# A change to a kernel

A Trainium2 kernel in Tile for eight cores. Each change is traced through the code before it is run; then its result is given, and at the end why.

## The inputs

From the reference program:

~~~python
kernel_name = 'mk_seq_postln_d1_jaxref_r8_615207'
_drawn_inputs = setup_float32
def setup_float32(seed: int=0):
    np.random.seed(seed)
    _w = jnp.asarray
    def _L0_attn_setup():
        import jax, jax.numpy as jnp
        import numpy as np
        from jax import lax
        D_MODEL = 128
        N_HEADS = 8
        D_HEAD = 64
        D_INNER = N_HEADS * D_HEAD
        B, T = (4, 512)
        LN_EPS = 1e-05
        NORM_EPS = 1e-12
        key = jax.random.key(0)
        ks = jax.random.split(key, 6)
        s_proj = (2.0 / (D_MODEL + D_INNER)) ** 0.5
        x = jax.random.normal(ks[0], (B, T, D_MODEL), jnp.float32)
        Wq = jax.random.normal(ks[1], (D_MODEL, D_INNER), jnp.float32) * s_proj
        Wk = jax.random.normal(ks[2], (D_MODEL, D_INNER), jnp.float32) * s_proj
        Wv = jax.random.normal(ks[3], (D_MODEL, D_INNER), jnp.float32) * s_proj
        Wa = jax.random.normal(ks[4], (D_MODEL, D_INNER), jnp.float32) * s_proj
        ba = jnp.full((D_INNER,), 3.0, jnp.float32)
        Wo = jax.random.normal(ks[5], (D_INNER, D_MODEL), jnp.float32) * s_proj
        gamma = jnp.ones((D_MODEL,), jnp.float32)
        beta = jnp.zeros((D_MODEL,), jnp.float32)
        return {'x': x, 'Wq': Wq, 'Wk': Wk, 'Wv': Wv, 'Wa': Wa, 'ba': ba, 'Wo': Wo, 'gamma': gamma, 'beta': beta}
    _L0_attn_in = _L0_attn_setup()
    def _L0_ffn_setup():
        import jax, jax.numpy as jnp
        import numpy as np
        H = 128
        F = 512
        E = 8
        K = 2
        B, S = (2, 128)
        key = jax.random.key(0)
        k0, k1, k2, k3, k4 = jax.random.split(key, 5)
        s = 0.02
        x = jax.random.normal(k0, (B, S, H), dtype=jnp.float32)
        Wr = jax.random.normal(k1, (E, H), dtype=jnp.float32) * s
        W1 = jax.random.normal(k2, (E, H, F), dtype=jnp.float32) * s
        W3 = jax.random.normal(k3, (E, H, F), dtype=jnp.float32) * s
        W2 = jax.random.normal(k4, (E, F, H), dtype=jnp.float32) * s
        return {'x': x, 'Wr': Wr, 'W1': W1, 'W2': W2, 'W3': W3}
    _L0_ffn_in = _L0_ffn_setup()
    _d = {'L0_attn_x': _L0_attn_in['x'], 'L0_attn_Wq': _L0_attn_in['Wq'], 'L0_attn_Wk': _L0_attn_in['Wk'], 'L0_attn_Wv': _L0_attn_in['Wv'], 'L0_attn_Wa': _L0_attn_in['Wa'], 'L0_attn_ba': _L0_attn_in['ba'], 'L0_attn_Wo': _L0_attn_in['Wo'], 'L0_attn_gamma': _L0_attn_in['gamma'], 'L0_attn_beta': _L0_attn_in['beta'], 'L0_ffn_Wr': _L0_ffn_in['Wr'], 'L0_ffn_W1': _L0_ffn_in['W1'], 'L0_ffn_W2': _L0_ffn_in['W2'], 'L0_ffn_W3': _L0_ffn_in['W3']}
    _x0 = _d['L0_attn_x']
    _d['L0_attn_x'] = jax.random.normal(jax.random.fold_in(jax.random.key(0), 1), (16, 256, 128), dtype=_x0.dtype)
    del _x0
    return _d
def setup_float32(seed=0):
    import zlib
    import numpy as np
    out = dict(_drawn_inputs(seed))
    spreads = {'L0_attn_ba': (3.0, 0.2), 'L0_attn_gamma': (1.0, 0.2), 'L0_attn_beta': (0.0, 0.1)}
    factors = {'L0_ffn_Wr': 7.781, 'L0_ffn_W1': 6.858, 'L0_ffn_W2': 6.834, 'L0_ffn_W3': 6.823}
    for name, (base, spread) in spreads.items():
        noise = np.random.default_rng([zlib.crc32(name.encode()), seed]).standard_normal(out[name].shape)
        drawn = base * np.exp(spread * noise) if base else spread * noise
        out[name] = jnp.asarray(drawn.astype(out[name].dtype))
    for name, factor in factors.items():
        out[name] = (out[name] * factor).astype(out[name].dtype)
    return out
def setup_inputs():
    return {k: jnp.asarray(v).astype(jnp.bfloat16) for k, v in setup_float32(0).items()}
~~~

## The kernel

This version passes the check below.

~~~python
import numpy as np
import concourse.bass as bass
import concourse.tile as tile
from concourse import mybir
F32 = mybir.dt.float32
F32R = mybir.dt.float32r
F16 = mybir.dt.float16
BF = mybir.dt.bfloat16
ALU = mybir.AluOpType
ACTF = mybir.ActivationFunctionType
LN2 = 0.6931471805599453
def input_shard_spec():
    return {"L0_attn_x": (("core_a", "core_b", "hbm"), None, None)}
def _consts():
    p = np.arange(128)[:, None]
    f = np.arange(128)[None, :]
    ident = (p == f).astype(np.float32)
    cmask = (f >= p).astype(np.float32)
    m0 = -(p > f).astype(np.float32)
    m1 = (p <= f).astype(np.float32)
    row0 = np.broadcast_to(p == 0, (128, 128)).astype(np.float32)
    hind = np.stack([(p[:, 0] < 64), (p[:, 0] >= 64)], axis=1).astype(np.float32)
    return np.concatenate([ident, row0, m0, m1, cmask, hind], axis=1)
class _Op:
    __slots__ = ("eng", "cost", "fn", "deps", "new", "use", "prio", "end", "succ", "pad")
class _Plan:
    LAT = {("PE", "PE"): 0.0, ("PE", "ACT"): 0.19, ("PE", "DVE"): 0.19, ("POOL", "POOL"): 0.1}
    def __init__(self):
        self.ops, self.users = [], {}
    def add(self, eng, cost, fn, *deps, new=(), use=(), base=0.0, pad=None):
        o = _Op()
        o.eng, o.cost, o.fn, o.new, o.use, o.prio, o.pad = eng, cost, fn, list(new), list(use), base, pad
        o.deps = [d for d in deps if d is not None]
        o.end, o.succ = None, []
        for d in o.deps:
            d.succ.append(o)
        for t in o.new + o.use:
            self.users.setdefault(t, []).append(o)
        self.ops.append(o)
        return o
    def order(self, nbanks, slack=0.12, start=0.0):
        for o in reversed(self.ops):
            o.prio = o.cost + max([o.prio] + [q.prio + 0.12 for q in o.succ])
        free = {"PE": start, "ACT": start, "DVE": start, "POOL": start}
        bank_at = [0.0] * nbanks
        holder = [None] * nbanks
        where, todo, out = {}, list(self.ops), []
        while todo:
            for k in range(nbanks):
                t = holder[k]
                if t is not None and all(u.end is not None for u in self.users[t]):
                    bank_at[k], holder[k] = max(u.end for u in self.users[t]) + 0.12, None
            avail = sorted((bank_at[k], k) for k in range(nbanks) if holder[k] is None)
            cand = []
            for o in todo:
                if any(d.end is None for d in o.deps):
                    continue
                late = o.pad is not None and o.pad[0] == "h"
                ok = [a for a in avail if late or a[1] != nbanks - 1]
                if len(o.new) > len(ok):
                    continue
                est = max([free[o.eng]] + [d.end + self.LAT.get((d.eng, o.eng), 0.14) for d in o.deps])
                if o.new:
                    est = max(est, ok[len(o.new) - 1][0])
                cand.append((est, o, ok))
            best = {}
            for est, o, _ in cand:
                best[o.eng] = min(best.get(o.eng, 1e9), est)
            eng = min(best, key=best.get)
            est, o, ok = max((c for c in cand if c[1].eng == eng and c[0] <= best[eng] + slack), key=lambda c: (c[1].prio, -c[0]))
            gap = est - free[eng]
            for n, t in enumerate(o.new):
                k = ok[n][1]
                where[t], holder[k] = k, t
            free[eng] = o.end = est + o.cost
            todo.remove(o)
            out.append((est, len(out), o, gap))
        out.sort(key=lambda r: (r[0], r[1]))
        return out, where
def kernel(tc, ins, outs):
    nc = tc.nc
    out = outs[0]
    x = ins["L0_attn_x"]
    V, S, G, T, Y = nc.vector, nc.scalar, nc.gpsimd, nc.tensor, nc.sync
    c16n = _consts()
    import ml_dtypes
    c16d = nc.inline_tensor(c16n.astype(ml_dtypes.bfloat16))
    with (
        tc.sbuf_pool(name="const", bufs=1) as cp,
        tc.sbuf_pool(name="work", bufs=1) as wp,
        tc.sbuf_pool(name="rot", bufs=6) as rp,
        tc.psum_pool(name="ps", bufs=1) as pp,
    ):
        xt = wp.tile([128, 4, 128], BF, name="xt")
        for b in range(2):
            Y.dma_start(out=xt[:, 2 * b:2 * b + 2, :], in_=x[b, :, :].rearrange("(p c) d -> p c d", c=2))
        c16 = cp.tile([128, 642], BF, name="c16")
        S.dma_start(out=c16[:], in_=c16d[:, :])
        gb = cp.tile([128, 2], BF, name="gb")
        Y.dma_start(out=gb[:, 0:1], in_=ins["L0_attn_gamma"][:].rearrange("(p o) -> p o", o=1))
        Y.dma_start(out=gb[:, 1:2], in_=ins["L0_attn_beta"][:].rearrange("(p o) -> p o", o=1))
        ba = cp.tile([128, 512], BF, name="ba")
        V.memset(ba[:].bitcast(mybir.dt.uint32), 0)
        Y.dma_start(out=ba[0:1, :], in_=ins["L0_attn_ba"][:].rearrange("(o f) -> o f", o=1))
        wr = cp.tile([8, 128], BF, name="wr")
        Y.dma_start(out=wr[:], in_=ins["L0_ffn_Wr"][:, :])
        wts = {}
        for n in ("Wa", "Wk", "Wv", "Wq"):
            wts[n] = cp.tile([128, 512], F32R, name=n)
            G.dma_start(out=wts[n][:], in_=ins["L0_attn_" + n][:, :])
        wa, wk, wq, wv = (wts[n] for n in ("Wa", "Wk", "Wq", "Wv"))
        wo = cp.tile([128, 4, 128], F32R, name="wo")
        last = G.dma_start(out=wo[:], in_=ins["L0_attn_Wo"][:, :].rearrange("(i p) d -> p i d", p=128))
        w1 = cp.tile([128, 8, 512], BF, name="w1")
        w3 = cp.tile([128, 8, 512], BF, name="w3")
        w2 = cp.tile([128, 8, 4, 128], BF, name="w2")
        with tc.issue_after(last.ins):
            for h in range(2):
                e2 = slice(4 * h, 4 * h + 4)
                G.dma_start(out=w1[:, e2, :], in_=ins["L0_ffn_W1"][e2, :, :].rearrange("e p f -> p e f"))
                G.dma_start(out=w3[:, e2, :], in_=ins["L0_ffn_W3"][e2, :, :].rearrange("e p f -> p e f"))
                G.dma_start(out=w2[:, e2, :, :], in_=ins["L0_ffn_W2"][e2, :, :].rearrange("e (p c) d -> p e c d", c=4))
        identb, row0 = c16[:, 0:128], c16[:, 128:256]
        cmask = c16[:, 512:640]
        hind = c16[:, 640:642]
        idf = cp.tile([128, 128], F32, name="idf")
        V.tensor_copy(idf[:], identb)
        identf = idf[:]
        eps = cp.tile([128, 1], F32, name="eps")
        V.memset(eps[:], 1e-5)
        c8 = cp.tile([128, 1], F32, name="c8")
        V.memset(c8[:], 8.0 * LN2)
        zt = cp.tile([128, 512], BF, name="zt")
        V.memset(zt[:].bitcast(mybir.dt.uint32), 0)
        mcum = cp.tile([128, 2, 128], F16, name="mcum")
        V.tensor_copy(mcum[:].rearrange("p a b -> p (a b)"), c16[:, 256:512])
        gbf = cp.tile([128, 2], F32, name="gbf")
        V.tensor_copy(gbf[:], gb[:])
        wrT = cp.tile([128, 8], BF, name="wrT")
        id16 = cp.tile([128, 128], F16, name="id16")
        V.tensor_copy(id16[:], identb)
        vz = []
        for b in range(2):
            t = wp.tile([128, 2, 4, 4, 64], F32R, name=f"vz{b}")
            (V if b == 0 else G).memset(t[:, :, :, 1:3, :].bitcast(F32), 0.0)
            vz.append(t)
        every = wp.tile([128, 2, 8, 256], BF, name="every")
        mine = [wp.tile([128, 256], BF, name=f"mine{b}") for b in range(2)]
        plan = _Plan()
        add = plan.add
        ps, sb = {}, {}
        PE, ACT, DVE, POOL = "PE", "ACT", "DVE", "POOL"
        def tile(name, shape, dt=F32, pool=None):
            sb[name] = (pool or wp).tile(shape, dt, name=name)
            return sb[name]
        def pv(name, n, pat=None, **k):
            ap = ps[name][:, 0:n]
            return ap.rearrange(pat, **k) if pat else ap
        cm = cmask.rearrange("p (o f) -> p o f", o=1).broadcast_to([128, 2, 128])
        expset = []
        def newton(y, v, t, src, dep, eng, e, cost):
            d = add(eng, cost, lambda: e.tensor_scalar(v[:], src, 1e-5, None, ALU.add), dep)
            d = add(eng, cost, lambda: e.tensor_scalar(y[:].bitcast(mybir.dt.int32), v[:].bitcast(mybir.dt.int32), -0.5, 1597463007.0, ALU.mult, ALU.add), d)
            for _ in range(3):
                d = add(eng, cost, lambda: e.tensor_tensor(t[:], y[:], y[:], ALU.mult), d)
                d = add(eng, cost, lambda: e.tensor_tensor(t[:], t[:], v[:], ALU.mult), d)
                d = add(eng, cost, lambda: e.tensor_scalar(t[:], t[:], -0.5, 1.5, ALU.mult, ALU.add), d)
                d = add(eng, cost, lambda: e.tensor_tensor(y[:], y[:], t[:], ALU.mult), d)
            return d
        def stats(tag, src, dep, how, use=()):
            st, mv, rs = tile("st" + tag, [128, 2, 6]), tile("mv" + tag, [128, 2, 2]), tile("rs" + tag, [128, 2])
            ag = []
            for j in range(2):
                d = add(DVE, 0.2, lambda j=j: V.bn_stats(st[:, j, :], src(j)), dep, use=use)
                ag.append(add(DVE, 0.08, lambda j=j: V.bn_aggr(mv[:, j, :], st[:, j, :]), d))
            if how == "pool":
                nv, nt = tile("nv" + tag, [128, 2]), tile("nt" + tag, [128, 2])
                a = add(POOL, 0.05, lambda: None, *ag)
                return mv, rs, newton(rs, nv, nt, mv[:, :, 1], a, POOL, G, 0.2)
            d = add(ACT, 0.19, lambda: S.activation(rs[:], mv[:, :, 1], ACTF.Ln, bias=eps[:]), *ag, how)
            d = add(ACT, 0.1, lambda: S.activation(rs[:], rs[:], ACTF.Exp, scale=-0.5), d)
            return mv, rs, d
        R = [dict() for _ in range(2)]
        tab6 = add(ACT, 1.28, lambda: S.preload_act_table_set("natural_log_exp_and_others"))
        def attention(b):
            r = R[b]
            x_b = xt[:, 2 * b:2 * b + 2, :]
            mv, rs, d = stats(f"a{b}", lambda j: x_b[:, j, :], None, tab6)
            expset.append(d)
            xh = tile(f"xh{b}", [128, 2, 128])
            xhT, xnT = f"xhT{b}", tile(f"xnT{b}", [128, 256], F32R)
            tr = []
            for j in range(2):
                q = add(DVE, 0.26, lambda j=j: V.tensor_scalar(xh[:, j, :], x_b[:, j, :], mv[:, j, 0:1], rs[:, j:j + 1], ALU.subtract, ALU.mult), d)
                tr.append(add(PE, 0.15, lambda j=j: T.transpose(pv(xhT, 256)[:, 128 * j:128 * (j + 1)], xh[:, j, :], identf), q,
                              new=[xhT] if j == 0 else [], use=[xhT] if j else []))
            xn = add(DVE, 0.45, lambda: V.tensor_scalar(xnT[:].rearrange("p (q j) -> p j q", j=2), pv(xhT, 256, "p (j q) -> p j q", j=2),
                                                        gbf[:, 0:1], gbf[:, 1:2], ALU.mult, ALU.add), *tr, use=[xhT])
            sp = tile(f"sp{b}", [128, 2, 512], F16)
            spd = []
            for j in range(2):
                zt_ = f"z{b}{j}"
                u = tile(f"u{b}{j}", [128, 512])
                def zmm(j=j, zt_=zt_):
                    T.matmul(pv(zt_, 512), row0, ba[:], start=True, stop=False)
                    T.matmul(pv(zt_, 512), xnT[:, 128 * j:128 * (j + 1)], wa[:], start=False, stop=True)
                z = add(PE, 0.53, zmm, xn, new=[zt_])
                uu = add(ACT, 0.48, lambda u=u, zt_=zt_: S.activation(u[:], pv(zt_, 512), ACTF.Exp, scale=-1.0), z, tab6, use=[zt_])
                spd.append(add(ACT, 0.52, lambda u=u, j=j: S.activation(sp[:, j, :], u[:], ACTF.Ln, bias=1.0), uu))
            expset.extend(spd)
            kh, qh = tile(f"kh{b}", [128, 4, 256], F32R), tile(f"qh{b}", [128, 4, 256], F32R)
            ssn = f"ss{b}"
            hat, ssd = [], []
            for ip in range(2):
                isl = slice(2 * ip, 2 * ip + 2)
                Pn, kn, qn = f"P{b}{ip}", f"k{b}{ip}", f"q{b}{ip}"
                em, ep = tile(f"em{b}{ip}", [128, 2, 256]), tile(f"ep{b}{ip}", [128, 2, 256])
                ksq = tile(f"ksq{b}{ip}", [128, 2, 256], BF)
                def pmm(ip=ip, Pn=Pn):
                    for k in range(2):
                        i = 2 * ip + k
                        for j in range(2):
                            T.matmul(pv(Pn, 512)[:, 256 * k + 128 * j:256 * k + 128 * (j + 1)], sp[:, j, 128 * i:128 * (i + 1)], mcum[:, j, :], start=True, stop=True)
                def kqmm(w, n, ip=ip):
                    for k in range(2):
                        i = 2 * ip + k
                        T.matmul(pv(n, 512)[:, 256 * k:256 * (k + 1)], w[:, 128 * i:128 * (i + 1)], xnT[:], start=True, stop=True)
                P = add(PE, 0.3, pmm, *spd, new=[Pn], pad=Pn)
                e1 = add(ACT, 0.48, lambda em=em, Pn=Pn: S.activation(em[:].rearrange("p a b -> p (a b)"), pv(Pn, 512), ACTF.Exp), P, use=[Pn])
                e2 = add(ACT, 0.48, lambda ep=ep, Pn=Pn: S.activation(ep[:].rearrange("p a b -> p (a b)"), pv(Pn, 512), ACTF.Exp, scale=-1.0), P, use=[Pn])
                expset.extend([e1, e2])
                K = add(PE, 0.27, lambda kn=kn, ip=ip: kqmm(wk, kn, ip), P, new=[kn], pad=kn)
                Q = add(PE, 0.27, lambda qn=qn, ip=ip: kqmm(wq, qn, ip), P, e1, new=[qn], pad=qn)
                sq = add(ACT, 0.48, lambda ksq=ksq, kn=kn: S.activation(ksq[:].rearrange("p a b -> p (a b)"), pv(kn, 512), ACTF.Square), K, use=[kn])
                hk = add(DVE, 0.6, lambda isl=isl, kn=kn, em=em: V.tensor_tensor(kh[:, isl, :], pv(kn, 512, "p (a b) -> p a b", a=2), em[:], ALU.mult), K, e1, use=[kn])
                hq = add(DVE, 0.6, lambda isl=isl, qn=qn, ep=ep: V.tensor_tensor(qh[:, isl, :], pv(qn, 512, "p (a b) -> p a b", a=2), ep[:], ALU.mult), Q, e2, use=[qn])
                hat.append((hk, hq))
                def ssmm(ip=ip, ksq=ksq):
                    for k in range(2):
                        i = 2 * ip + k
                        for j in range(2):
                            T.matmul(pv(ssn, 16)[:, 8 * j + 2 * i:8 * j + 2 * i + 2], ksq[:, k, 128 * j:128 * (j + 1)], hind, start=True, stop=True)
                ssd.append(add(PE, 0.1, ssmm, sq, new=[ssn] if ip == 0 else [], use=[ssn] if ip else []))
            rn = tile(f"rn{b}", [128, 2, 8])
            d = add(DVE, 0.08, lambda: V.tensor_scalar(rn[:].rearrange("p a b -> p (a b)"), pv(ssn, 16), 1e-24, None, ALU.max), *ssd, use=[ssn])
            d = add(ACT, 0.11, lambda: S.activation(rn[:], rn[:], ACTF.Ln, scale=65536.0), d)
            rnd = add(ACT, 0.2, lambda: S.activation(rn[:], rn[:], ACTF.Exp, scale=-0.5, bias=c8[:]), d)
            expset.append(rnd)
            vzd = []
            for j in range(2):
                vn = f"v{b}{j}"
                m = add(PE, 0.27, lambda j=j, vn=vn: T.matmul(pv(vn, 512), xnT[:, 128 * j:128 * (j + 1)], wv[:], start=True, stop=True), xn, ssd[1], new=[vn], pad=vn)
                vzd.append(add(DVE, 0.6, lambda j=j, vn=vn: V.tensor_tensor(
                    vz[b][:, j, :, ::3, :], pv(vn, 512, "p (i two d) -> p i two d", i=4, two=2),
                    rn[:, j, :].rearrange("p (i two o) -> p i two o", two=2, o=1).broadcast_to([128, 4, 2, 64]), ALU.mult), m, rnd, use=[vn]))
            at = tile(f"at{b}", [128, 4, 2, 3, 128], F32R)
            oT = tile(f"oT{b}", [128, 4, 256], F32R)
            ypn = f"yp{b}"
            last = []
            for i in range(4):
                hk, hq = hat[i // 2]
                sn = [f"s{b}{i}{par}" for par in range(2)]
                def smm(i=i, sn=sn):
                    for par in range(2):
                        rows = slice(64 * par, 64 * par + 64)
                        T.matmul(pv(sn[par], 256), kh[rows, i, 0:128], qh[rows, i, :], start=True, stop=True)
                    for par in range(2):
                        rows = slice(64 * par, 64 * par + 64)
                        T.matmul(ps[sn[par]][:, 256:384], kh[rows, i, 128:256], qh[rows, i, 128:256], start=True, stop=True)
                s = add(PE, 0.4, smm, hk, hq, new=sn, pad=sn[0])
                ad = []
                for par in range(2):
                    ad.append(add(ACT, 0.16, lambda i=i, par=par, sn=sn: S.activation(at[:, i, par, 1, :], ps[sn[par]][:, 128:256], ACTF.Copy), s, use=[sn[par]]))
                    ad.append(add(DVE, 0.34, lambda i=i, par=par, sn=sn: V.tensor_tensor(
                        at[:, i, par, 0::2, :], pv(sn[par], 384, "p (a b) -> p a b", a=3)[:, 0::2, :], cm, ALU.mult), s, use=[sn[par]]))
                on = f"o{b}{i}"
                def avmm(i=i, on=on):
                    for par in range(2):
                        T.matmul(pv(on, 256), vz[b][:, 0, i, 2 * par:2 * par + 2, :].rearrange("p a b -> p (a b)"),
                                 at[:, i, par, 0:2, :].rearrange("p a b -> p (a b)"), start=(par == 0), stop=False, skip_group_check=True)
                    for par in range(2):
                        T.matmul(ps[on][:, 128:256], vz[b][:, 1, i, 2 * par:2 * par + 2, :].rearrange("p a b -> p (a b)"),
                                 at[:, i, par, 2, :], start=False, stop=True, skip_group_check=True)
                a = add(PE, 0.53, avmm, *ad, *vzd, new=[on], pad=on)
                o = add(ACT, 0.27, lambda i=i, on=on: S.activation(oT[:, i, :], pv(on, 256), ACTF.Copy), a, use=[on])
                def proj(i=i):
                    for j in range(2):
                        T.matmul(pv(ypn, 256)[:, 128 * j:128 * (j + 1)], oT[:, i, j::2], wo[:, i, :],
                                 start=(i == 0 and j == 0), stop=(i == 3), skip_group_check=True)
                last = [add(PE, 0.27, proj, o, *last, new=[ypn] if i == 0 else [], use=[ypn] if i else [])]
            y = tile(f"y{b}", [128, 2, 128])
            r["y"] = y
            r["yd"] = add(DVE, 0.34, lambda: V.scalar_tensor_tensor(y[:], x_b, 2.0, pv(ypn, 256, "p (a b) -> p a b", a=2), ALU.mult, ALU.add), *last, use=[ypn])
        def norm1(b):
            r = R[b]
            y = r["y"]
            mv, rs, d = stats(f"b{b}", lambda j: y[:, j, :], r["yd"], tab6 if b == 0 else "pool")
            if b == 0:
                expset.append(d)
            r.update(mv=mv, rs=rs, rsd=d)
        def router(b, tab):
            r = R[b]
            y, mv, rs, d = r["y"], r["mv"], r["rs"], r["rsd"]
            x1 = tile(f"x1{b}", [128, 2, 128])
            xpn = f"xp{b}"
            x1d, tr = [], []
            for j in range(2):
                x1d.append(add(DVE, 0.26, lambda j=j: V.tensor_scalar(x1[:, j, :], y[:, j, :], mv[:, j, 0:1], rs[:, j:j + 1], ALU.subtract, ALU.mult), d))
                tr.append(add(PE, 0.2, lambda j=j: T.transpose(pv(xpn, 256)[:, 128 * j:128 * (j + 1)], x1[:, j, :], identf), x1d[j],
                              new=[xpn] if j == 0 else [], use=[xpn] if j else []))
            xhi, xlo = tile(f"xhi{b}", [128, 256], BF), tile(f"xlo{b}", [128, 256], BF)
            x16 = tile(f"x16{b}", [128, 2, 128], F16)
            hi = add(ACT, 0.27, lambda: S.activation(xhi[:], pv(xpn, 256), ACTF.Copy), *tr, use=[xpn])
            lo = add(DVE, 0.34, lambda: V.tensor_tensor(xlo[:], pv(xpn, 256), xhi[:], ALU.subtract), hi, use=[xpn])
            h16 = add(ACT, 0.31, lambda: S.activation(x16[:], x1[:], ACTF.Copy), *x1d)
            lgn, yan = f"lg{b}", f"ya{b}"
            prev, yad = [], None
            for part, pd in ((xhi, hi), (xlo, lo)):
                def lmm(part=part):
                    for j in range(2):
                        T.matmul(pv(lgn, 16)[:, 8 * j:8 * j + 8], part[:, 128 * j:128 * (j + 1)], wrT[:],
                                 start=(part is xhi and j == 0), stop=part is xlo, skip_group_check=True)
                def rmm(part=part):
                    for j in range(2):
                        T.matmul(pv(yan, 256)[:, 128 * j:128 * (j + 1)], part[:, 128 * j:128 * (j + 1)], identb,
                                 start=(part is xhi and j == 0), stop=False, skip_group_check=True)
                prev = [add(PE, 0.06, lmm, pd, *prev, new=[lgn] if part is xhi else [], use=[lgn] if part is xlo else [])]
                yad = add(PE, 0.15, rmm, pd, yad, new=[yan] if part is xhi else [], use=[yan] if part is xlo else [])
            lg = lambda: pv(lgn, 16, "p (j e) -> p j e", j=2)
            m8, th = tile(f"m8{b}", [128, 2, 8]), tile(f"th{b}", [128, 2, 1])
            g1, g2, ww = tile(f"g1{b}", [128, 2, 8]), tile(f"g2{b}", [128, 2, 8]), tile(f"ww{b}", [128, 2, 8])
            md = [add(DVE, 0.08, lambda j=j: V.max(m8[:, j, :], lg()[:, j, :]), *prev, use=[lgn]) for j in range(2)]
            d = add(DVE, 0.07, lambda: V.tensor_tensor(th[:], m8[:, :, 0:1], m8[:, :, 1:2], ALU.subtract), *md)
            thd = add(ACT, 0.1, lambda: S.activation(th[:], th[:], ACTF.Tanh, scale=0.5), d, tab)
            d2 = add(DVE, 0.09, lambda: V.tensor_tensor(g2[:], lg(), m8[:, :, 1:2].broadcast_to([128, 2, 8]), ALU.is_ge), *md, use=[lgn])
            d1 = add(DVE, 0.09, lambda: V.tensor_tensor(g1[:], lg(), m8[:, :, 0:1].broadcast_to([128, 2, 8]), ALU.is_ge), *md, use=[lgn])
            d2 = add(DVE, 0.08, lambda: V.tensor_scalar(g2[:], g2[:], 0.5, None, ALU.mult), d2)
            d1 = add(DVE, 0.09, lambda: V.tensor_tensor(g1[:], g1[:], g2[:], ALU.subtract), d1, d2)
            wd = [add(DVE, 0.14, lambda j=j: V.scalar_tensor_tensor(ww[:, j, :], g1[:, j, :], th[:, j, :], g2[:, j, :], ALU.mult, ALU.add), thd, d1) for j in range(2)]
            dg = tile(f"dg{b}", [128, 8, 2, 128], F16)
            xw = tile(f"xw{b}", [128, 8, 256], BF)
            xwd = []
            for q in range(4):
                esl = slice(2 * q, 2 * q + 2)
                dd = []
                if b == 0 and q == 0:
                    for k in range(2):
                        for j in range(2):
                            dd.append(add(DVE, 0.16, lambda k=k, j=j: V.tensor_scalar(dg[:, k, j, :], id16[:], ww[:, j, k:k + 1], None, ALU.mult), *wd))
                else:
                    for k in range(2):
                        dd.append(add(POOL, 0.6, lambda e=2 * q + k: G.tensor_tensor(
                            dg[:, e, :, :], id16[:].rearrange("p (o q) -> p o q", o=1).broadcast_to([128, 2, 128]),
                            ww[:, :, e:e + 1].broadcast_to([128, 2, 128]), ALU.mult), *wd))
                wn = f"w{b}{q}"
                def wmm(q=q, wn=wn):
                    for k in range(2):
                        for j in range(2):
                            T.matmul(pv(wn, 512)[:, 256 * k + 128 * j:256 * k + 128 * (j + 1)], x16[:, j, :], dg[:, 2 * q + k, j, :], start=True, stop=True)
                w = add(PE, 0.3, wmm, *dd, h16, new=[wn], pad=wn)
                xwd.append(add(ACT, 0.48, lambda esl=esl, wn=wn: S.activation(xw[:, esl, :], pv(wn, 512, "p (a b) -> p a b", a=2), ACTF.Copy), w, use=[wn]))
            r.update(xhi=xhi, xw=xw, hi=hi, xwd=xwd, yad=yad, yan=yan)
        silus, muls = [], []
        def moe(b, tab):
            r = R[b]
            xhi, xw, yan = r["xhi"], r["xw"], r["yan"]
            prev, pg, ph3 = r["yad"], None, None
            for un in range(16):
                e, c2 = un // 2, un % 2
                n1, n3 = f"h1{b}{un}", f"h3{b}{un}"
                box = {}
                def hmm_(w, n, x, e=e, c2=c2):
                    for k in range(2):
                        T.matmul(pv(n, 512)[:, 256 * k:256 * (k + 1)], w[:, e, 2 * c2 + k::4], x, start=True, stop=True)
                def silu(n1=n1, box=box):
                    box["g"] = rp.tile([128, 512], BF, name="g")
                    S.activation(box["g"][:], pv(n1, 512), ACTF.Silu)
                def mul(n3=n3, box=box):
                    box["hm"] = rp.tile([128, 512], BF, name="hm")
                    V.tensor_tensor(box["hm"][:], pv(n3, 512), box["g"][:], ALU.mult)
                def w2mm(e=e, c2=c2, box=box):
                    for k in range(2):
                        c = 2 * c2 + k
                        for j in range(2):
                            T.matmul(pv(yan, 256)[:, 128 * j:128 * (j + 1)], box["hm"][:, 256 * k + 128 * j:256 * k + 128 * (j + 1)], w2[:, e, c, :],
                                     start=False, stop=(e == 7 and c == 3), skip_group_check=True)
                a1 = add(PE, 0.27, lambda n1=n1, f=hmm_: f(w1, n1, xhi[:]), r["hi"], muls[-4] if len(muls) > 3 else None, new=[n1], pad=n1)
                g = add(ACT, 0.48, silu, a1, tab, pg, use=[n1])
                silus.append(g)
                a3 = add(PE, 0.27, lambda n3=n3, f=hmm_, e=e: f(w3, n3, xw[:, e, :]), r["xwd"][e // 2], a1, new=[n3], pad=n3)
                m = add(DVE, 0.6, mul, g, a3, ph3, use=[n3])
                muls.append(m)
                prev = add(PE, 0.27, w2mm, m, prev, use=[yan])
                pg, ph3 = g, m
            r["yd2"] = prev
        def norm2(b, how):
            r = R[b]
            yan = r["yan"]
            mv, rs, d = stats(f"c{b}", lambda j: pv(yan, 256)[:, 128 * j:128 * (j + 1)], r["yd2"], how, use=[yan])
            for j in range(2):
                add(DVE, 0.26, lambda j=j: V.tensor_scalar(mine[b][:, 128 * j:128 * (j + 1)], pv(yan, 256)[:, 128 * j:128 * (j + 1)],
                                                          mv[:, j, 0:1], rs[:, j:j + 1], ALU.subtract, ALU.mult), d, use=[yan], base=5.0 if b == 0 else 0.0)
        def wrt():
            T.transpose(ps["wrt"][:].bitcast(BF)[:, 0:8], wr[:], c16[0:8, 0:8])
        wd0 = add(PE, 0.1, wrt, new=["wrt"])
        add(DVE, 0.07, lambda: V.tensor_copy(wrT[:], ps["wrt"][:].bitcast(BF)[:, 0:8]), wd0, use=["wrt"], base=30.0)
        attention(0)
        attention(1)
        norm1(0)
        tab18 = add(ACT, 1.28, lambda: S.preload_act_table_set("silu_and_others"), *expset)
        norm1(1)
        router(0, tab18)
        router(1, tab18)
        moe(0, tab18)
        moe(1, tab18)
        norm2(0, "pool")
        tab6b = add(ACT, 1.28, lambda: S.preload_act_table_set("natural_log_exp_and_others"), *silus)
        norm2(1, tab6b)
        order, where = plan.order(8)
        eng = {mybir.EngineType.PE, mybir.EngineType.Activation, mybir.EngineType.DVE}
        with tc.manual_schedule(engines=eng):
            warm = pp.tile([128, 512], F32, name="warm", tag="bank7")
            spare = True
            def busy(n):
                for _ in range(n):
                    T.matmul(warm[:], zt[:, 0:128], zt[:], start=True, stop=True)
            busy(11)
            for est, _, o, gap in order:
                for t in o.new:
                    spare = spare and where[t] != 7
                    ps[t] = pp.tile([128, 512], F32, name=t, tag=f"bank{where[t]}")
                if o.eng == PE and spare and est > 6.0:
                    busy(int(gap / 0.24))
                o.fn()
        for b in range(2):
            ev = every[:, b, :, :]
            with tc.collective(replica_groups=[list(range(8))], shared_outs=[ev], sems=1) as cc:
                (recv,) = cc.sems
                cc.remote_dma_broadcast_einops(ev, mine[b][:], remote_sem=recv, repeat="R p f -> S p R f")
                cc.wait_inc(recv, 16, acquire=[ev])
            Y.dma_start(out=out[:, :, :].rearrange("(r b) (p j) d -> b p r (j d)", b=2, j=2)[b], in_=ev)
~~~

## The check

Each version is built for the chip and then run in the instruction-level simulator with its race detector on. The run must end, and the outputs must be finite and agree with the reference within bounds. A version can fail by a data race, a semaphore race, a deadlock, NaN or inf, wrong values, a read of memory that it has not written, or a refusal by the build. The simulator fills memory that was never written with NaN and refuses most reads of bytes that still belong to an earlier tile. Tile gives a tile its slot at its first write; tiles of one tag take their slots in the order in which the code first writes them, while other ready work may be reordered; a deadlock over slots is found when the kernel is built. The race detector takes semaphore waits and drains, with what follows from them, as order. Queue order serves between TensorE's matmuls and transposes, except in the row-tile case below; on another engine it does not order a compute instruction's write after an earlier compute instruction's read, whatever the distance. It also counts as data races, when nothing orders them, two engines on one PSUM bank and 32-partition quadrant, reads included; two matmuls from different row tiles of one tiling mode into one bank and quadrant; and two Pool instructions in which different Q7 cores both read or both write the same 16 partitions, the cores being counted from each operand's start partition. A wait on an engine's compute instruction covers its earlier compute instructions. Most reads of SBUF or PSUM bytes last written under another tensor's name are refused, padding included.

## Change 1, to the kernel above

~~~diff
--- before.py
+++ after.py
@@ -38,7 +38,7 @@
             self.users.setdefault(t, []).append(o)
         self.ops.append(o)
         return o
-    def order(self, nbanks, slack=0.12, start=0.0):
+    def order(self, nbanks, slack=0.3, start=0.0):
         for o in reversed(self.ops):
             o.prio = o.cost + max([o.prio] + [q.prio + 0.12 for q in o.succ])
         free = {"PE": start, "ACT": start, "DVE": start, "POOL": start}
@@ -198,15 +198,20 @@
                                                         gbf[:, 0:1], gbf[:, 1:2], ALU.mult, ALU.add), *tr, use=[xhT])
             sp = tile(f"sp{b}", [128, 2, 512], F16)
             spd = []
-            for j in range(2):
-                zt_ = f"z{b}{j}"
-                u = tile(f"u{b}{j}", [128, 512])
-                def zmm(j=j, zt_=zt_):
-                    T.matmul(pv(zt_, 512), row0, ba[:], start=True, stop=False)
-                    T.matmul(pv(zt_, 512), xnT[:, 128 * j:128 * (j + 1)], wa[:], start=False, stop=True)
-                z = add(PE, 0.53, zmm, xn, new=[zt_])
-                uu = add(ACT, 0.48, lambda u=u, zt_=zt_: S.activation(u[:], pv(zt_, 512), ACTF.Exp, scale=-1.0), z, tab6, use=[zt_])
-                spd.append(add(ACT, 0.52, lambda u=u, j=j: S.activation(sp[:, j, :], u[:], ACTF.Ln, bias=1.0), uu))
+            for ip in range(2):
+                zn = f"z{b}{ip}"
+                u = tile(f"u{b}{ip}", [128, 512])
+                cs = slice(256 * ip, 256 * ip + 256)
+                def zb(cs=cs, zn=zn):
+                    T.matmul(pv(zn, 256), row0, ba[:, cs], start=True, stop=False, skip_group_check=True)
+                    T.matmul(ps[zn][:, 256:512], row0, ba[:, cs], start=False, stop=False, skip_group_check=True)
+                def zmm(cs=cs, zn=zn):
+                    for j in range(2):
+                        T.matmul(ps[zn][:, 256 * j:256 * j + 256], xnT[:, 128 * j:128 * (j + 1)], wa[:, cs], start=False, stop=True, skip_group_check=True)
+                z = add(PE, 0.25, zb, tr[0], new=[zn])
+                z = add(PE, 0.25, zmm, xn, z, use=[zn])
+                uu = add(ACT, 0.48, lambda u=u, zn=zn: S.activation(u[:], pv(zn, 512), ACTF.Exp, scale=-1.0), z, tab6, use=[zn])
+                spd.append(add(ACT, 0.52, lambda u=u, cs=cs: S.activation(sp[:, :, cs], u[:].rearrange("p (j c) -> p j c", j=2), ACTF.Ln, bias=1.0), uu))
             expset.extend(spd)
             kh, qh = tile(f"kh{b}", [128, 4, 256], F32R), tile(f"qh{b}", [128, 4, 256], F32R)
             ssn = f"ss{b}"
@@ -225,7 +230,7 @@
                     for k in range(2):
                         i = 2 * ip + k
                         T.matmul(pv(n, 512)[:, 256 * k:256 * (k + 1)], w[:, 128 * i:128 * (i + 1)], xnT[:], start=True, stop=True)
-                P = add(PE, 0.3, pmm, *spd, new=[Pn], pad=Pn)
+                P = add(PE, 0.3, pmm, spd[ip], new=[Pn], pad=Pn)
                 e1 = add(ACT, 0.48, lambda em=em, Pn=Pn: S.activation(em[:].rearrange("p a b -> p (a b)"), pv(Pn, 512), ACTF.Exp), P, use=[Pn])
                 e2 = add(ACT, 0.48, lambda ep=ep, Pn=Pn: S.activation(ep[:].rearrange("p a b -> p (a b)"), pv(Pn, 512), ACTF.Exp, scale=-1.0), P, use=[Pn])
                 expset.extend([e1, e2])
@@ -360,7 +365,7 @@
                 w = add(PE, 0.3, wmm, *dd, h16, new=[wn], pad=wn)
                 xwd.append(add(ACT, 0.48, lambda esl=esl, wn=wn: S.activation(xw[:, esl, :], pv(wn, 512, "p (a b) -> p a b", a=2), ACTF.Copy), w, use=[wn]))
             r.update(xhi=xhi, xw=xw, hi=hi, xwd=xwd, yad=yad, yan=yan)
-        silus, muls = [], []
+        silus, muls, w2s = [], [], []
         def moe(b, tab):
             r = R[b]
             xhi, xw, yan = r["xhi"], r["xw"], r["yan"]
@@ -388,9 +393,10 @@
                 g = add(ACT, 0.48, silu, a1, tab, pg, use=[n1])
                 silus.append(g)
                 a3 = add(PE, 0.27, lambda n3=n3, f=hmm_, e=e: f(w3, n3, xw[:, e, :]), r["xwd"][e // 2], a1, new=[n3], pad=n3)
-                m = add(DVE, 0.6, mul, g, a3, ph3, use=[n3])
+                m = add(DVE, 0.6, mul, g, a3, ph3, w2s[-5] if len(w2s) > 4 else None, use=[n3])
                 muls.append(m)
                 prev = add(PE, 0.27, w2mm, m, prev, use=[yan])
+                w2s.append(prev)
                 pg, ph3 = g, m
             r["yd2"] = prev
         def norm2(b, how):
@@ -402,10 +408,10 @@
                                                           mv[:, j, 0:1], rs[:, j:j + 1], ALU.subtract, ALU.mult), d, use=[yan], base=5.0 if b == 0 else 0.0)
         def wrt():
             T.transpose(ps["wrt"][:].bitcast(BF)[:, 0:8], wr[:], c16[0:8, 0:8])
-        wd0 = add(PE, 0.1, wrt, new=["wrt"])
-        add(DVE, 0.07, lambda: V.tensor_copy(wrT[:], ps["wrt"][:].bitcast(BF)[:, 0:8]), wd0, use=["wrt"], base=30.0)
         attention(0)
         attention(1)
+        wd0 = add(PE, 0.1, wrt, expset[-1], new=["wrt"])
+        add(DVE, 0.07, lambda: V.tensor_copy(wrT[:], ps["wrt"][:].bitcast(BF)[:, 0:8]), wd0, use=["wrt"], base=18.0)
         norm1(0)
         tab18 = add(ACT, 1.28, lambda: S.preload_act_table_set("silu_and_others"), *expset)
         norm1(1)
~~~

### Trace

1. Hunks in order.
 - `slack=0.12` becomes `0.3`: the greedy order of PE, ACT and DVE ops changes, and with it bank assignment.
 - The gate `z` is split by feature halves (`cs`, 256 columns) instead of token halves. Each `z{b}{ip}` bank gets a bias part `zb` and a data part `zmm`; `u` and `sp` writes follow.
 - `P` depends on `spd[ip]` only.
 - A list `w2s` is added; `mul` gains the dependency `w2s[-5]`.
 - The `wrt` transpose and its copy to `wrT` move after both attentions, depend on `expset[-1]`, and the copy's `base` falls from 30 to 18.

2. Written bits of `z`. For ip=0, `zb` writes columns 0:256 with `start=True`: the bank's bits are cleared, then set for 0:256. The second matmul writes 256:512 with `start=False`; those bits are clear, so it overwrites. The Trainium skill's PSUM page gives this idiom: `first_mm` only on the first matmul in the bank, later groups on disjoint columns. `zmm` then adds to both halves with `start=False`. Could another group in the same bank clear bits between `zb` and `zmm`? `new=[zn]` on `zb` and `use=[zn]` on `zmm` and the Exp hold the bank until the Exp ends, so no other tile occupies it. The second op names `z` as dependency, so PE issue order is `zb`, then `zmm`, and matmul writes land in issue order.

3. Operands of `z`. `row0` is [128,128] bf16 and `ba[:, cs]` is [128,256] bf16; the output is [128,256] fp32, 1 KiB, within one bank. `xnT[:, 128j:128j+128]` and `wa[:, cs]` are both F32R with K=128. `ba` rows 1 to 127 come from the memset and row 0 from the DMA, so no unwritten byte enters.

4. Layout. Column 256*j + c of bank ip holds token half j, feature 256*ip + c. `u[:].rearrange("p (j c) -> p j c", j=2)` has shape [128,2,256], and `sp[:, :, cs]` has the same. For ip=1, c=0, j=1: bank column 256 goes to `sp[:, 1, 256]`. That is the old value. Both `cs` and `zn` are bound as lambda defaults.

5. Is `P` with `spd[ip]` enough? `pmm` for ip=0 reads i=0,1, columns 0:256, both j; ip=1 reads i=2,3, columns 256:512. Exactly `cs` of the same ip. `K` and `Q` depend on `P`, which implies `xn`. Closed by `sp[:, j, 128 * i:128 * (i + 1)]`.

6. `hm` slots. `rp` has 6 bufs. The n-th `hm` reuses the slot of n-6, released by `w2mm` n-6. When `m` is built for n=5, `w2s` holds entries 0 to 4 and `w2s[-5]` is w2mm 0; for n=6 it is w2mm 1; for n=31, w2mm 26. So every `mul` is emitted after `w2mm` n-5, and `w2mm` ops are chained through `prev` inside one `moe`. Across the boundary, n=16 needs the slot of 10 and depends on w2mm 11, itself chained after 10. For n=21, w2mm 16 is named and the slot needs 15. Does 16 follow 15? In `moe(1)`, `prev` starts at `r["yad"]`, so that link is absent; but n=20 depends on w2mm 15 and n=21 follows n=20 through `ph3`. Closed for all n. No slot cycle. For `g`, `a1` waits on `muls[-4]`, which is enough.

7. Bank exhaustion in `order`. `zb` now takes its bank after `tr[0]`, before `xn`. Could early `z` banks starve what frees them? `xn` needs `xhT`, already held from `tr[0]`, and `tr[1]` uses that bank. Four z and two `xhT` banks make six of the seven open to ordinary ops, and all six free without a new bank. Later holders (`ss`, `yp`, `ya`, `h1`) are as before, but the larger slack may pick another interleaving. A dead end would stop the Python builder at `min(best, ...)`; no concrete dead end follows from the lines.

8. Emission order against bank reuse. `out.sort` orders by `est`; a new holder's `est` is at least the last user's end plus 0.12, and a dependant's `est` is at least its dependency's end. Slack changes the choice, not this relation. So users precede the next tile of the tag in the code.

9. `wrT`. Who writes it before `lmm` reads it? `lmm` depends on `pd, *prev` and names neither the copy nor `wd0`. Previously the transpose had no dependency and the copy priority 30, so both came out first. Now `expset[-1]` is the Exp writing `rn1` (last append of `attention(1)`), and only plan times order copy and `lmm(0)`.

10. Rough plan times. First `lmm` needs attention 0 complete, `norm1(0)` (about 1.2), `x1`, transposes and the `xhi` copy. Attention 0: about 8 us to its `rnd`, then `vzd`, masks, projection and `y` near 13, `lmm` near 16. `rnd1` needs both ACT front parts, about 5.2 each plus the 1.28 table load, with attention 0's copies of 2.4 interleaved: roughly 12 to 15. The `wrt` then takes 0.1 on PE, and the copy 0.07 on DVE. So the copy is normally ready before `lmm(0)`, but narrowly.

11. Can DVE starve the copy? Its priority is about 18; attention 1's `y` carries about 24 and router 0 about 28. With slack 0.3, ready ops of higher priority go first. DVE gaps arise while scores wait for two banks, `norm1(0)` waits on ACT, and `lmm` waits on transposes and ACT; any gap over 0.3 admits the copy. The estimate neither proves nor excludes an inversion. If `lmm` came first it would read unwritten `wrT`. The `wrt` operands themselves are unchanged: `wr` [8,128] and `c16[0:8, 0:8]`; its bf16 pairs lie in 8 contiguous slots, aligned and even.

12. Races from the move. `ps["wrt"]` is one bank held until its copy, so no other engine enters it. `tab18` is unaffected, since the new ops are not ACT ops.

13. Weighing. The gate split, the `P` dependency and the `hm` dependency are all closed. The riskiest new access is the `lmm` read of `wrT[:]`, held only by the planned order between `rnd1` plus the copy and router 0; the closing line is `wd0 = add(PE, 0.1, wrt, expset[-1], new=["wrt"])` together with `base=18.0`, which places it probably ahead. The forecast is a pass, with a read of unwritten `wrT` as the main alternative.

Verdict before the run: it passes the check (chance of passing: 66 in 100).

### Result

The version read memory that it had not written, or went out of bounds.

~~~text
concourse.bass_interp.WorkerFailure: Worker process crashed during simulation: 1 (exit code 1), 2 (exit code 1), 3 (exit code 1), 4 (exit code 1), 5 (exit code 1), 6 (exit code 1), 7 (exit code 1), 8 (exit code 1)
Worker 1 raised RuntimeError: Attempt to read data for sbuf tensor wrT_151 (id: 25) accessed memory that's uninitialized
(The other workers' errors are in this exception's `raised`, and on stderr.)
~~~

## Trying a fix

Steps 9 and 11 named it: the message's unwritten `wrT` is what `lmm` reads when emitted before the copy, since no plan edge joins them and `expset[-1]` plus `base=18.0` delay the copy. A repair can make both routers' `lmm` depend on that copy.

~~~diff
--- before.py
+++ after.py
@@ -320,5 +320,5 @@
             h16 = add(ACT, 0.31, lambda: S.activation(x16[:], x1[:], ACTF.Copy), *x1d)
             lgn, yan = f"lg{b}", f"ya{b}"
-            prev, yad = [], None
+            prev, yad = [wrd], None
             for part, pd in ((xhi, hi), (xlo, lo)):
                 def lmm(part=part):
@@ -412,5 +412,5 @@
         attention(1)
         wd0 = add(PE, 0.1, wrt, expset[-1], new=["wrt"])
-        add(DVE, 0.07, lambda: V.tensor_copy(wrT[:], ps["wrt"][:].bitcast(BF)[:, 0:8]), wd0, use=["wrt"], base=18.0)
+        wrd = add(DVE, 0.07, lambda: V.tensor_copy(wrT[:], ps["wrt"][:].bitcast(BF)[:, 0:8]), wd0, use=["wrt"], base=18.0)
         norm1(0)
         tab18 = add(ACT, 1.28, lambda: S.preload_act_table_set("silu_and_others"), *expset)
~~~

`wrd` is bound before `router(0)` runs, and a dependant's `est` lies after its dependency's end, so the copy is always emitted before `lmm`. The new edge changes priorities and may change bank choices. The early `h1` banks are freed by Silus that wait only on `expset`, never on `lmm`, so `wrt` can still find a bank. What remains is a second fault that the failed read hid; a pass is likely. Chance of passing: 87 in 100.

The patched version passed the check.

The run confirms that the missing edge was the fault; the patched version was not run on a chip. The patch cures it with a true dependency: `prev` is unpacked into the `add` of `lmm`, so each router's first `lmm` is planned after the copy, and through it after `expset[-1]`. "wait only on `expset`" is false: Silu also names `a1` and `pg`, though for the first four `h1` banks neither leads to `lmm`.

## Why change 1 failed

The deciding rule comes from the code: `order` places ops by listed dependencies, engine and bank times, and priority, and Tile takes dependencies from the order in which `o.fn()` traces them. Before the change an early start protected the read: `wd0` had no dependency and the copy had `base=30.0`.

A chip would be harmed too (not run): the emitted program multiplies by whatever bytes SBUF holds.

The trace in hindsight. Step 9 found the place: `lmm` "names neither the copy nor `wd0`". Step 10 then went wrong by settling it with rough times: "the copy is normally ready before `lmm(0)`, but narrowly". Its 12 to 15 us rests on a sum of ACT costs, 1.28 + 2 × 5.2 + 2.4 = 14.08, with no wait in it. The 5.2 is low as well: the printed ACT costs of one front part, up to `rnd`, are 0.29 + 2.0 + 2.88 + 0.31 = 5.48. The 16 us, and the priorities of about 24 and 28 in step 11, are stated without a sum.

Step 11 rightly left an inversion open, but looked only at DVE starvation. In the failing version `wrt` must also win the PE at priority 0.1 + 18.07 + 0.12 = 18.29, and it needs a bank other than 7, because `late` requires a `pad` starting with "h". Both were printed and neither was counted.

Step 8 states the planner's guarantee correctly: a dependant follows its dependency. Applied to `lmm`, which had no such dependency, it shows that nothing held the order. The patched version brings the read under that guarantee. Step 13's "places it probably ahead" is false: the run read `wrT` before the copy had written it.

Step 6 counts the slots of `hm` by n and calls them closed for all n, but slots follow the order of emission. `moe(1)` starts with `ph3` as `None`, and `mul` 16 is held only behind `mul` 12 and `w2mm` 11, so nothing named puts it after `mul` 13 to 15. That gap did not cause this failure.

To carry over. When a change delays an op or lowers its priority in a hand-made planner that emits code in planned order, check that every reader of its output names it as a dependency, directly or through a chain. Estimated times do not replace the edge, since Tile orders a read only after writes traced before it.
